# A change to a kernel

A Trainium2 kernel in raw Bass. Each change is traced through the code before it is run; then its result is given, and at the end why.

## The inputs

From the reference program:

~~~python
kernel_name = 'mk_sandwich_d1_jaxref_r8_1c7572'
~~~

The reference program's inputs, by name, type and shape:

~~~text
L0_attn_hidden_states: float32 [2, 1024, 128]
L0_attn_W_basis: float32 [64, 128]
L0_attn_W_v: float32 [128, 128]
L0_attn_b_v: float32 [128]
L0_attn_W_o: float32 [128, 128]
L0_attn_b_o: float32 [128]
L0_ffn_gate_w: float32 [64, 128]
L0_ffn_gate_bias: float32 [64]
L0_ffn_Wg: float32 [64, 88, 128]
L0_ffn_Wu: float32 [64, 88, 128]
L0_ffn_Wd: float32 [64, 128, 88]
L0_ffn_Sg: float32 [176, 128]
L0_ffn_Su: float32 [176, 128]
L0_ffn_Sd: float32 [128, 176]
~~~

## The kernel

This version passes the check below. Parts that the changes do not touch are left out, as marked.

~~~python
from contextlib import ExitStack
import numpy as np
import concourse.bass as bass
from concourse import mybir
F32 = mybir.dt.float32
F32R = mybir.dt.float32r
ACT = mybir.ActivationFunctionType
ALU = mybir.AluOpType
AX = mybir.AxisListType
P = 128
EXPERTS = 64
GROUPS = 8
TOP_GROUPS = 4
ROUTED_SCALE = 2.5
EPS = 1e-5
MASKED = -1e30
TAKEN = -3e38
PACK = 8
PER_CHUNK = P // PACK
def build(nc, x, w_basis_t, w_v_t, b_v, w_o_t, b_o, gate_w_t, gate_bias, w_experts, w_shared_up,
          w_shared_down, out):
    batches, seq, C = x.shape
    R = w_basis_t.shape[1]
    TILES = batches * seq // P
    QUADS = TILES // 4
    QPB = seq // 512
    TPB = seq // P
    ROUNDS, SETS = w_experts.shape[0], w_experts.shape[1]
    SHARED, _, TWO_S = w_shared_up.shape
    SROWS = TWO_S // 2
    SCALE = 1.0 / float(R) ** 0.5
    E = EXPERTS
    GE = E // GROUPS
# ... lines 34 to 36 left out
    with ExitStack() as ctx:
        def sb(name, shape, dt=F32):
            return ctx.enter_context(nc.sbuf_tensor(name, shape, dt))
        def sem(name):
            return ctx.enter_context(nc.semaphore(name))
        ps = ctx.enter_context(nc.psum_tensor("ps", [P, 8, 512], F32))
        ident = sb("ident", [P, P])
        mask_rows = sb("mask_rows", [P, P])
        mask_cols = sb("mask_cols", [P, P])
        lower = sb("lower", [P, GROUPS, GROUPS])
        wb_sb = sb("wb_sb", [P, R])
        wv_sb = sb("wv_sb", [P, P])
        wo_sb = sb("wo_sb", [P, P])
        gw_sb = sb("gw_sb", [P, E])
# ... lines 51 to 53 left out
        x_sb = sb("x_sb", [P, TILES, C])
        x1_sb = sb("x1_sb", [P, TILES, C])
        stats = sb("stats", [P, 4, 6])
        mv = sb("mv", [P, 4, 2])
        rstd = sb("rstd", [P, 4])
        var_e = sb("var_e", [P, 4])
        minus_half = sb("minus_half", [P, 4])
        xn = sb("xn", [P, 2, 4, C])
        xn_t = sb("xn_t", [P, 2, 512])
        lat_k = sb("lat_k", [R + 1, TILES * P])
        lat_q = sb("lat_q", [R + 1, TILES * P])
        v_t = sb("v_t", [P, 2, 512])
        vals = sb("vals", [P, TILES, C + 4])
        neg_max = sb("neg_max", [P, TILES])
        arena = sb("arena", [P, 2 * TPB * 512])
        exp_t = arena[:, :].rearrange("p (k j n) -> p k j n", k=2, j=TPB)
        half = TPB * 512
# ... lines 71 to 75 left out
        att = sb("att", [P, 2, 4, C])
        xn2 = sb("xn2", [P, 4, C])
# ... lines 78 to 101 left out
        w_raw = sb("w_raw", [P, SETS, 3 * P])
        w_hi = sb("w_hi", [P, SETS, 3 * P], F32R)
        w_lo = sb("w_lo", [P, SETS, 3 * P], F32R)
        hid = sb("hid", [P, 2, 512])
        hid_hi = sb("hid_hi", [P, 2, 512], F32R)
        hid_lo = sb("hid_lo", [P, 2, 512], F32R)
        s_x = [sem(f"x_loaded{q}") for q in range(QUADS)]
        s_w = sem("small_weights_loaded")
        s_const = sem("constants_made")
        s_pool = sem("pool_step")
        s_dve = sem("dve_step")
        s_act = sem("act_step")
        s_var = sem("variance_ready")
        s_rstd = sem("rstd_ready")
        s_xn = sem("xn_ready")
        s_xn_tp = sem("xn_transposed_psum")
        s_xn_t = sem("xn_t_ready")
        s_lat = sem("latent_psum")
        s_lat_k = sem("lat_k_ready")
        s_lat_q = sem("lat_q_ready")
        s_vtp = sem("v_t_psum")
        s_vt = sem("v_t_ready")
        s_vp = sem("vals_psum")
        s_v = sem("vals_ready")
        s_rows = sem("score_rows_psum")
        s_max = sem("row_max_ready")
        s_mrow = sem("max_row_psum")
        s_qmax = sem("lat_q_max_ready")
        s_cols = sem("score_cols_psum")
        s_diag = sem("diagonal_masked")
        s_exp = sem("exp_ready")
        s_pv = sem("att_psum")
        s_att = sem("att_ready")
        s_xn2 = sem("xn2_ready")
        s_x2p = sem("x2_t_psum")
        s_x2 = sem("x2_t_ready")
        s_xhi = sem("x_hi_ready")
        s_xlo = sem("x_lo_ready")
        s_lg = sem("logits_psum")
        s_sc = sem("scores_ready")
# ... lines 142 to 160 left out
        s_yp = sem("y_psum")
        s_y = sem("y_ready")
        s_out = sem("out_stored")
        W_LOADS = 7
        def A(q):
            return [("A", q, r) for r in range(4)]
        def B(q):
            return [("M", q, 0)] + [("B", q, j) for j in range(4 * (q % QPB) + 4)]
        def one(names):
            return [(n[0], int(n[1]), h) for n in names.split() for h in range(1 + (n[0] == "C"))]
        def mix(long, short):
            out_, k = [], 0
            for n, st in enumerate(long):
                out_.append(st)
                while k < len(short) and (k + 1) * len(long) <= (n + 1) * len(short):
                    out_.append(short[k])
                    k += 1
            return out_ + short[k:]
        ORDER = (one("P0 P1") + A(0) + one("P2") + mix(B(0), A(1)) + one("P3") + mix(B(1), A(2))
                 + one("C0 D0 E0") + mix(B(2), A(3)) + one("C1 D1 H0 E1") + B(3)
                 + one("C2 D2 G0 H1 E2 C3 D3 G1 H2 E3 G2 H3 G3"))
        def keys_of(q):
            return 4 * (q % QPB) + 4
        def cols_before(q):
            return sum(keys_of(k) for k in range(q))
        def stage_before(at, kinds):
            found = [st for st in ORDER[:at] if st[0] in kinds]
            return found[-1] if found else None
        STEPS0 = 4 * SHARED
        PER_ROUND = 4 * SETS
        ALL_STEPS = STEPS0 + ROUNDS * PER_ROUND
        LAG = 2
        AHEAD = 2
        WD = 2 * P
        def later(s, n):
            return not isinstance(s, int) or s >= n
        block = ctx.enter_context(nc.Block())
        @block.sync
        def _(sp):
            sp.dma_start(x_sb[:, 0:4, :], x_tiles[:, 0:4, :]).then_inc(s_x[0], 16)
            sp.dma_start(wb_sb[:], w_basis_t).then_inc(s_w, 16)
            sp.dma_start(wv_sb[:], w_v_t).then_inc(s_w, 16)
            sp.dma_start(wo_sb[:], w_o_t).then_inc(s_w, 16)
            sp.dma_start(bv_sb[:], b_v).then_inc(s_w, 16)
            sp.dma_start(bo_sb[:], b_o.to_broadcast([P, C])).then_inc(s_w, 16)
            sp.dma_start(gw_sb[:], gate_w_t).then_inc(s_w, 16)
            sp.dma_start(gb_sb[:], gate_bias.to_broadcast([P, E])).then_inc(s_w, 16)
            for q in range(1, QUADS):
                sp.dma_start(x_sb[:, 4 * q:4 * q + 4, :],
                             x_tiles[:, 4 * q:4 * q + 4, :]).then_inc(s_x[q], 16)
            for c in range(SHARED):
                sp.dma_start(sh_raw[:, c, 0:2 * SROWS], w_shared_up[c]).then_inc(s_shl, 16)
                sp.dma_start(sh_raw[0:SROWS, c, WD:WD + P], w_shared_down[c]).then_inc(s_shl, 16)
            for c in range(SETS):
                sp.dma_start(w_raw[:, c, :], w_experts[0, c]).then_inc(s_wl[c], 16)
            with sp.Fori(0, ROUNDS - 1) as r:
                for c in range(SETS):
                    sp.wait_ge(s_whi, r * SETS + (c + 1))
                    sp.wait_ge(s_wlo, r * SETS + (c + 1))
                    sp.dma_start(w_raw[:, c, :], w_experts[r + 1, c]).then_inc(s_wl[c], 16)
            for q in range(QUADS):
                sp.wait_ge(s_y, q + 1)
                sp.dma_start(out_tiles[:, 4 * q:4 * q + 4, :],
                             x_sb[:, 4 * q:4 * q + 4, :]).then_inc(s_out, 16)
            sp.wait_ge(s_out, 16 * QUADS)
        @block.gpsimd
        def _(pool):
            g = nc.gpsimd
            steps = [0]
            def link(ins):
                steps[0] += 1
                ins.then_inc(s_pool, 1)
                pool.wait_ge(s_pool, steps[0])
            g.memset(ident[:], 0.0)
            g.memset(minus_half[:], -0.5)
            g.memset(mask_rows[:], 0.0)
            g.memset(mask_cols[:], 0.0)
            g.memset(lower[:], 0.0)
            g.memset(hid[:], 0.0)
            link(g.memset(vals[:, :, C:C + 4], 1.0))
            link(g.memset(lat_k[R:R + 1, :], 1.0))
            g.affine_select(out=ident[:], in_=ident[:], compare_op=ALU.not_equal, fill=1.0, base=0,
                            pattern=[[-1, P]], channel_multiplier=1)
            g.affine_select(out=mask_rows[:], in_=mask_rows[:], compare_op=ALU.is_ge, fill=MASKED,
                            base=0, pattern=[[-1, P]], channel_multiplier=1)
            g.affine_select(out=mask_cols[:], in_=mask_cols[:], compare_op=ALU.is_ge, fill=MASKED,
                            base=0, pattern=[[1, P]], channel_multiplier=-1)
            g.affine_select(out=lower[:], in_=lower[:], compare_op=ALU.is_ge, fill=1.0, base=0,
                            pattern=[[-1, GROUPS], [1, GROUPS]],
                            channel_multiplier=0).then_inc(s_const, 1)
            def low_part(q):
                pool.wait_ge(s_x2, q + 1)
                pool.wait_ge(s_xhi, q + 1)
                g.tensor_tensor(x_lo[:, 512 * q:512 * q + 512], x2_t[:, :], x_hi[:, 512 * q:512 * q + 512],
                                ALU.subtract).then_inc(s_xlo, 1)
            def inv_sqrt(n):
                pool.wait_ge(s_var, n + 1)
                link(g.tensor_scalar(var_e[:], mv[:, :, 1], EPS, None, ALU.add))
                g.tensor_tensor(rstd[:], var_e[:], minus_half[:], ALU.pow).then_inc(s_rstd, 1)
            norms = 0
            for what, q, _ in ORDER:
                for _ in range({"P": 1, "D": 2}.get(what, 0)):
                    inv_sqrt(norms)
                    norms += 1
                if what == "M":
                    pool.wait_ge(s_lat_k, q + 1)
                    g.tensor_copy(lat_q[0:R, 512 * q:512 * q + 512],
                                  lat_k[0:R, 512 * q:512 * q + 512]).then_inc(s_lat_q, 1)
                elif what == "E":
                    low_part(q)
            def hidden(k, s, rows=P):
                pool.wait_ge(s_gated, s + 1)
                pool.wait_ge(s_upw, s + 1)
                if later(s, 2):
                    pool.wait_ge(s_hlo, s - 1)
                g.tensor_tensor(hid[0:rows, k, :], gated[0:rows, k, :], up_w[0:rows, k, :],
                                ALU.mult).then_inc(s_hid, 1)
            for s in range(STEPS0):
                hidden(s % 2, s, SROWS)
            with pool.Fori(0, ROUNDS) as r:
                for k in range(PER_ROUND):
                    hidden(k % 2, r * PER_ROUND + (STEPS0 + k))
            for q in range(QUADS):
                inv_sqrt(norms + q)
        @block.scalar
        def _(act):
            a = nc.scalar
            def project(q):
                k = q % 2
                act.wait_ge(s_xn_tp, q + 1)
                if q >= 2:
                    act.wait_ge(s_vtp, q - 1)
                a.copy(xn_t[:, k, :], ps[:, 0, :]).then_inc(s_xn_t, 1)
                act.wait_ge(s_lat, q + 1)
                a.copy(lat_k[0:R, 512 * q:512 * q + 512], ps[0:R, 1, :]).then_inc(s_lat_k, 1)
                act.wait_ge(s_vtp, q + 1)
                act.wait_ge(s_w, 16 * W_LOADS)
                if q >= 2:
                    act.wait_ge(s_vp, q - 1)
                a.activation(v_t[:, k, :], ps[:, 0, :], ACT.Identity,
                             bias=bv_sb[:, 0:1]).then_inc(s_vt, 1)
                act.wait_ge(s_vp, q + 1)
                a.copy(vals[:, 4 * q:4 * q + 4, 0:C],
                       ps[:, 1, :].rearrange("p (t c) -> p t c", t=4)).then_inc(s_v, 1)
            def max_row(q):
                act.wait_ge(s_mrow, q + 1)
                a.copy(lat_q[R:R + 1, 512 * q:512 * q + 512],
                       ps[R:R + 1, 1, :]).then_inc(s_qmax, 1)
            def exp_cols(q, j):
                d = j - (keys_of(q) - 4)
                act.wait_ge(s_cols, cols_before(q) + j + 1)
                if d >= 0:
                    act.wait_ge(s_diag, 4 * q + d + 1)
                if q >= 2 and j == 0:
                    act.wait_ge(s_pv, 2 * q - 2)
                lo = P * max(d, 0)
                a.activation(exp_t[:, q % 2, j, lo:512],
                             ps[:, 4 + (cols_before(q) + j) % 2, lo:512], ACT.Exp,
                             scale=SCALE).then_inc(s_exp, 1)
            def expert_input(q):
                act.wait_ge(s_x2p, q + 1)
                if q >= 1:
                    act.wait_ge(s_lg, q)
                    act.wait_ge(s_xlo, q)
                a.copy(x2_t[:, :], ps[:, 0, :]).then_inc(s_x2, 1)
                a.copy(x_hi[:, 512 * q:512 * q + 512], ps[:, 0, :]).then_inc(s_xhi, 1)
                act.wait_ge(s_lg, q + 1)
                if q >= 2:
                    act.wait_ge(s_route, q - 1)
                a.activation(scores[:, q % 2].rearrange("p t e -> p (t e)"), ps[:, 1, 0:4 * E],
                             ACT.Sigmoid).then_inc(s_sc, 1)
            def repeat_route(q):
                act.wait_ge(s_route, q + 1)
                if q >= 1:
                    act.wait_ge(s_rtp, SETS * q)
                a.copy(route_x[:], route[:, :, :].unsqueeze(3).to_broadcast([P, 4, E, PACK])
                       ).then_inc(s_rx, 1)
            def keep_route(q):
                for g in range(SETS):
                    n = SETS * q + g
                    act.wait_ge(s_rtp, n + 1)
                    a.copy(route_w[:, g, 512 * q:512 * q + 512],
                           ps[:, 2 + n % 2, :]).then_inc(s_rw, 1)
            for what, q, n in ORDER:
                if what == "P":
                    project(q)
                elif what == "M":
                    max_row(q)
                elif what == "B":
                    exp_cols(q, n)
                elif what == "E":
                    expert_input(q)
                elif what == "H":
                    repeat_route(q)
                elif what == "G":
                    keep_route(q)
# ... lines 357 to 399 left out
        def _(dve):
            v = nc.vector
            steps = [0]
            def link(ins):
                steps[0] += 1
                ins.then_inc(s_dve, 1)
                dve.wait_ge(s_dve, steps[0])
            norms_done = [0]
            def norm(src, dst):
                for t in range(4):
                    ins = v.bn_stats(stats[:, t, :], src(t))
                link(ins)
                for t in range(4):
                    ins = v.bn_aggr(mv[:, t, :], stats[:, t, :])
                ins.then_inc(s_var, 1)
                norms_done[0] += 1
                dve.wait_ge(s_rstd, norms_done[0])
                for t in range(4):
                    ins = v.tensor_scalar(dst(t), src(t), mv[:, t, 0:1], rstd[:, t:t + 1],
                                          ALU.subtract, ALU.mult)
                return ins
            def flat(t3):
                return t3.rearrange("p a b -> p (a b)")
            def project(q):
                k = q % 2
                dve.wait_ge(s_x[q], 16)
                if q >= 2:
                    dve.wait_ge(s_xn_tp, q - 1)
                norm(lambda t: x_sb[:, 4 * q + t, :], lambda t: xn[:, k, t, :]).then_inc(s_xn, 1)
            def row_max(q, r):
                i = keys_of(q) - 4 + r
                first = 2 + (r % 2 if q % QPB == 0 else 0)
                rows = ps[:, first:4, :].rearrange("p a b -> p (a b)")
                if q == 0 and r == 0:
                    dve.wait_ge(s_const, 1)
                dve.wait_ge(s_rows, 4 * q + r + 1)
                link(v.tensor_tensor(rows[:, P * i:P * i + P], rows[:, P * i:P * i + P],
                                     mask_rows[:], ALU.add))
                v.tensor_reduce(neg_max[:, 4 * q + r:4 * q + r + 1], rows[:, 0:P * i + P],
                                AX.X, ALU.max, negate=True).then_inc(s_max, 1)
            def mask_diagonal(q, j):
                d = j - (keys_of(q) - 4)
                if d >= 0:
                    n = cols_before(q) + j
                    dve.wait_ge(s_cols, n + 1)
                    diag = ps[:, 4 + n % 2, P * d:P * d + P]
                    v.tensor_tensor(diag, diag, mask_cols[:], ALU.add).then_inc(s_diag, 1)
            def divide(q, h):
                dve.wait_ge(s_pv, 2 * q + h + 1)
                bank = ps[:, 6 + h, :].rearrange("p (t c) -> p t c", t=2)
                inv = row_sum_inv[:, 4 * q + 2 * h:4 * q + 2 * h + 2]
                link(v.reciprocal(inv, bank[:, :, C]))
                for t in range(2):
                    ins = v.scalar_tensor_tensor(
                        out=att[:, q % 2, 2 * h + t, :], in0=bank[:, t, 0:C],
                        scalar=inv[:, t:t + 1], in1=bo_sb[:], op0=ALU.mult, op1=ALU.add)
                ins.then_inc(s_att, 1)
            def norms(q):
                own = slice(4 * q, 4 * q + 4)
                dve.wait_ge(s_att, 2 * q + 2)
                if q >= 1:
                    dve.wait_ge(s_x2p, q)
                link(norm(lambda t: att[:, q % 2, t, :], lambda t: xn2[:, t, :]))
                link(v.tensor_tensor(flat(x1_sb[:, own, :]), flat(xn2[:, :, :]),
                                     flat(x_sb[:, own, :]), ALU.add))
                norm(lambda t: x1_sb[:, 4 * q + t, :], lambda t: xn2[:, t, :]).then_inc(s_xn2, 1)
            tt = v.tensor_tensor
            def choose_groups(q):
                k = q % 2
# ... lines 469 to 498 left out
            def choose_experts(q):
                k = q % 2
                for t in range(4):
                    ins = v.max(top8[:, t, :], masked[:, t, :])
                link(ins)
                for t in range(4):
                    ins = v.match_replace(left[:, t, :], top8[:, t, :], masked[:, t, :], TAKEN)
                link(ins)
                link(v.tensor_tensor(left[:], left[:], masked[:], ALU.not_equal))
                link(v.tensor_tensor(left[:], left[:], scores[:, k], ALU.mult))
                link(v.tensor_reduce(wsum[:], left[:], AX.X, ALU.add))
                link(v.tensor_scalar(wsum[:], wsum[:], 1e-20, None, ALU.add))
                link(v.reciprocal(winv[:], wsum[:]))
                link(v.tensor_scalar(winv[:], winv[:], ROUTED_SCALE, None, ALU.mult))
                if q >= 1:
                    dve.wait_ge(s_rx, q)
                v.tensor_tensor(route[:], left[:],
                                winv[:, :].unsqueeze(2).to_broadcast([P, 4, E]),
                                ALU.mult).then_inc(s_route, 1)
            for what, q, n in ORDER:
                if what == "P":
                    project(q)
                elif what == "A":
                    row_max(q, n)
                elif what == "B":
                    mask_diagonal(q, n)
                elif what == "C":
                    divide(q, n)
                elif what == "D":
                    norms(q)
                elif what == "H":
                    choose_groups(q)
                    choose_experts(q)
# ... lines 532 to 580 left out
            for q in range(QUADS):
                own = slice(4 * q, 4 * q + 4)
                dve.wait_ge(s_yp, q + 1)
                link(norm(lambda t: ps[:, q, P * t:P * t + P], lambda t: x_sb[:, 4 * q + t, :]))
                v.tensor_tensor(flat(x_sb[:, own, :]), flat(x_sb[:, own, :]),
                                flat(x1_sb[:, own, :]), ALU.add).then_inc(s_y, 1)
        @block.tensor
        def _(pe):
            t_ = nc.tensor
            def bank0_free(at):
                st = stage_before(at, "PE")
                if st:
                    pe.wait_ge({"P": s_vt, "E": s_xhi}[st[0]], st[1] + 1)
            def bank1_free(at):
                st = stage_before(at, "PME")
                if st:
                    pe.wait_ge({"P": s_v, "M": s_qmax, "E": s_sc}[st[0]], st[1] + 1)
            def project(q, at):
                k = q % 2
                bank0_free(at)
                pe.wait_ge(s_xn, q + 1)
                for t in range(4):
                    mm = t_.transpose(ps[:, 0, P * t:P * t + P], xn[:, k, t, :], ident[:])
                mm.then_inc(s_xn_tp, 1)
                pe.wait_ge(s_xn_t, q + 1)
                bank1_free(at)
                t_.matmul(ps[0:R, 1, :], wb_sb[:], xn_t[:, k, :], start=True,
                          stop=True).then_inc(s_lat, 1)
                t_.matmul(ps[:, 0, :], wv_sb[:], xn_t[:, k, :], start=True,
                          stop=True).then_inc(s_vtp, 1)
                pe.wait_ge(s_vt, q + 1)
                pe.wait_ge(s_lat_k, q + 1)
                for t in range(4):
                    mm = t_.matmul(ps[:, 1, P * t:P * t + P], v_t[:, k, P * t:P * t + P], wo_sb[:],
                                   start=True, stop=True)
                mm.then_inc(s_vp, 1)
            def score_rows(q, r):
                base = (q // QPB) * seq
                i = keys_of(q) - 4 + r
                free = 4 * q + r - (1 if q % QPB == 0 and r else 0)
                if free:
                    pe.wait_ge(s_max, free)
                pe.wait_ge(s_lat_k, q + 1)
                first = 2 + (r % 2 if q % QPB == 0 else 0)
                for lo in range(0, P * i + P, 512):
                    w = min(512, P * i + P - lo)
                    mm = t_.matmul(ps[:, first + lo // 512, 0:w],
                                   lat_k[0:R, 512 * q + P * r:512 * q + P * r + P],
                                   lat_k[0:R, base + lo:base + lo + w], start=True, stop=True)
                mm.then_inc(s_rows, 1)
            def max_row(q, at):
                bank1_free(at)
                pe.wait_ge(s_max, 4 * q + 4)
                for r in range(4):
                    mm = t_.matmul(ps[R:R + 1, 1, P * r:P * r + P],
                                   neg_max[:, 4 * q + r:4 * q + r + 1], ident[:], start=True,
                                   stop=True)
                mm.then_inc(s_mrow, 1)
            def score_cols(q, j):
                base = (q // QPB) * seq
                n = cols_before(q) + j
                lo = P * max(j - (keys_of(q) - 4), 0)
                pe.wait_ge(s_lat_q, q + 1)
                pe.wait_ge(s_qmax, q + 1)
                if n >= 2:
                    pe.wait_ge(s_exp, n - 1)
                t_.matmul(ps[:, 4 + n % 2, lo:512], lat_k[:, base + P * j:base + P * j + P],
                          lat_q[:, 512 * q + lo:512 * q + 512], start=True,
                          stop=True).then_inc(s_cols, 1)
            def weigh_values(q, h):
                pe.wait_ge(s_v, q + 1)
                pe.wait_ge(s_exp, cols_before(q) + keys_of(q))
                if q >= 1:
                    pe.wait_ge(s_att, 2 * q - 1 + h)
                for r in (2 * h, 2 * h + 1):
                    i = keys_of(q) - 4 + r
                    for j in range(i + 1):
                        mm = t_.matmul(ps[:, 6 + h, 256 * (r % 2):256 * (r % 2) + C + 1],
                                       exp_t[:, q % 2, j, P * r:P * r + P],
                                       vals[:, (q // QPB) * TPB + j, 0:C + 1], start=(j == 0),
                                       stop=(j == i))
                mm.then_inc(s_pv, 1)
            def expert_input(q, at):
                bank0_free(at)
                pe.wait_ge(s_xn2, q + 1)
                for t in range(4):
                    mm = t_.transpose(ps[:, 0, P * t:P * t + P], xn2[:, t, :], ident[:])
                mm.then_inc(s_x2p, 1)
                bank1_free(at)
                pe.wait_ge(s_x2, q + 1)
                for t in range(4):
                    mm = t_.matmul(ps[:, 1, E * t:E * t + E], x2_t[:, P * t:P * t + P], gw_sb[:],
                                   start=True, stop=True)
                mm.then_inc(s_lg, 1)
# ... lines 675 to 689 left out
            pe.wait_ge(s_w, 16 * W_LOADS)
            for at, (what, q, n) in enumerate(ORDER):
                if what == "P":
                    project(q, at)
                elif what == "A":
                    score_rows(q, n)
                elif what == "M":
                    max_row(q, at)
                elif what == "B":
                    score_cols(q, n)
                elif what == "C":
                    weigh_values(q, n)
                elif what == "E":
                    expert_input(q, at)
                elif what == "G":
# ... lines 705 to 766 left out
def kernel(L0_attn_hidden_states, L0_attn_W_basis, L0_attn_W_v, L0_attn_b_v, L0_attn_W_o,
# ... lines 768 to 771 left out
    E, I, H = L0_ffn_Wg.shape
# ... lines 773 to 794 left out
    args = [nc.dram_tensor(f"in_{k}", a.shape, F32, kind="ExternalInput").ap()
            for k, a in arrays.items()]
    out = nc.dram_tensor("out", arrays["x"].shape, F32, kind="ExternalOutput").ap()
# ... lines 798 to 801 left out
~~~

## The check

Each version is built for the chip and then run in the instruction-level simulator with its race detector on. The run must end, and the outputs must be finite and agree with the reference within bounds. A version can fail by a data race, a semaphore race, a deadlock, NaN or inf, wrong values, a read of memory that it has not written, or a refusal by the build. The simulator fills memory that was never written with NaN and refuses most reads of bytes that still belong to an earlier tile.

## Change 1, to the kernel above

~~~diff
--- before.py
+++ after.py
@@ -41,10 +41,15 @@
             return ctx.enter_context(nc.semaphore(name))
         ps = ctx.enter_context(nc.psum_tensor("ps", [P, 8, 512], F32))
         ident = sb("ident", [P, P])
-        mask_rows = sb("mask_rows", [P, P])
-        mask_cols = sb("mask_cols", [P, P])
+        ident_r = sb("ident_r", [P, P], F32R)
+        mask_f = sb("mask_f", [P, 2, P])
+        masks = sb("masks", [P, 2, P], F32R)
+        mask_rows = masks[:, 0, :]
+        mask_cols = masks[:, 1, :]
+        pick_f = sb("pick_f", [P, P])
+        pick = sb("pick", [P, P], F32R)
         lower = sb("lower", [P, GROUPS, GROUPS])
-        wb_sb = sb("wb_sb", [P, R])
+        wb_sb = sb("wb_sb", [P, 2 * R])
         wv_sb = sb("wv_sb", [P, P])
         wo_sb = sb("wo_sb", [P, P])
         gw_sb = sb("gw_sb", [P, E])
@@ -60,8 +65,10 @@
         minus_half = sb("minus_half", [P, 4])
         xn = sb("xn", [P, 2, 4, C])
         xn_t = sb("xn_t", [P, 2, 512])
-        lat_k = sb("lat_k", [R + 1, TILES * P])
-        lat_q = sb("lat_q", [R + 1, TILES * P])
+        lat_hi = sb("lat_hi", [P, TILES * P], F32R)
+        lat_lo = sb("lat_lo", [P, TILES * P], F32R)
+        lat_hl = sb("lat_hl", [P, TILES * P], F32R)
+        neg_max_t = sb("neg_max_t", [P, 2, 512], F32R)
         v_t = sb("v_t", [P, 2, 512])
         vals = sb("vals", [P, TILES, C + 4])
         neg_max = sb("neg_max", [P, TILES])
@@ -102,9 +109,9 @@
         w_raw = sb("w_raw", [P, SETS, 3 * P])
         w_hi = sb("w_hi", [P, SETS, 3 * P], F32R)
         w_lo = sb("w_lo", [P, SETS, 3 * P], F32R)
-        hid = sb("hid", [P, 2, 512])
-        hid_hi = sb("hid_hi", [P, 2, 512], F32R)
-        hid_lo = sb("hid_lo", [P, 2, 512], F32R)
+        hid = arena[:, 0:1024].rearrange("p (k n) -> p k n", k=2)
+        hid_hi = lat_hl[:, 0:1024].rearrange("p (k n) -> p k n", k=2)
+        hid_lo = lat_hl[:, 1024:2048].rearrange("p (k n) -> p k n", k=2)
         s_x = [sem(f"x_loaded{q}") for q in range(QUADS)]
         s_w = sem("small_weights_loaded")
         s_const = sem("constants_made")
@@ -117,8 +124,8 @@
         s_xn_tp = sem("xn_transposed_psum")
         s_xn_t = sem("xn_t_ready")
         s_lat = sem("latent_psum")
-        s_lat_k = sem("lat_k_ready")
-        s_lat_q = sem("lat_q_ready")
+        s_lhi = sem("lat_hi_ready")
+        s_llo = sem("lat_lo_ready")
         s_vtp = sem("v_t_psum")
         s_vt = sem("v_t_ready")
         s_vp = sem("vals_psum")
@@ -126,12 +133,13 @@
         s_rows = sem("score_rows_psum")
         s_max = sem("row_max_ready")
         s_mrow = sem("max_row_psum")
-        s_qmax = sem("lat_q_max_ready")
+        s_mhi = sem("neg_max_hi_ready")
+        s_mlo = sem("neg_max_t_ready")
         s_cols = sem("score_cols_psum")
-        s_diag = sem("diagonal_masked")
         s_exp = sem("exp_ready")
         s_pv = sem("att_psum")
         s_att = sem("att_ready")
+        s_x1 = sem("x1_ready")
         s_xn2 = sem("xn2_ready")
         s_x2p = sem("x2_t_psum")
         s_x2 = sem("x2_t_ready")
@@ -161,7 +169,7 @@
         s_yp = sem("y_psum")
         s_y = sem("y_ready")
         s_out = sem("out_stored")
-        W_LOADS = 7
+        W_LOADS = 8
         def A(q):
             return [("A", q, r) for r in range(4)]
         def B(q):
@@ -176,9 +184,10 @@
                     out_.append(short[k])
                     k += 1
             return out_ + short[k:]
-        ORDER = (one("P0 P1") + A(0) + one("P2") + mix(B(0), A(1)) + one("P3") + mix(B(1), A(2))
-                 + one("C0 D0 E0") + mix(B(2), A(3)) + one("C1 D1 H0 E1") + B(3)
-                 + one("C2 D2 G0 H1 E2 C3 D3 G1 H2 E3 G2 H3 G3"))
+        ORDER = (one("P0 P1 Q0 P2 Q1 V0") + A(0) + one("P3 Q2 V1") + mix(B(0), A(1))
+                 + one("Q3 V2") + one("C0") + mix(B(1), A(2)) + one("V3 D0 C1") + mix(B(2), A(3))
+                 + one("E0 D1 C2") + B(3)
+                 + one("E1 H0 D2 C3 K0 E2 D3 G0 H1 E3 K1 G1 H2 K2 G2 H3 K3 G3"))
         def keys_of(q):
             return 4 * (q % QPB) + 4
         def cols_before(q):
@@ -198,7 +207,8 @@
         @block.sync
         def _(sp):
             sp.dma_start(x_sb[:, 0:4, :], x_tiles[:, 0:4, :]).then_inc(s_x[0], 16)
-            sp.dma_start(wb_sb[:], w_basis_t).then_inc(s_w, 16)
+            for half in range(2):
+                sp.dma_start(wb_sb[:, R * half:R * half + R], w_basis_t).then_inc(s_w, 16)
             sp.dma_start(wv_sb[:], w_v_t).then_inc(s_w, 16)
             sp.dma_start(wo_sb[:], w_o_t).then_inc(s_w, 16)
             sp.dma_start(bv_sb[:], b_v).then_inc(s_w, 16)
@@ -233,21 +243,24 @@
                 pool.wait_ge(s_pool, steps[0])
             g.memset(ident[:], 0.0)
             g.memset(minus_half[:], -0.5)
-            g.memset(mask_rows[:], 0.0)
-            g.memset(mask_cols[:], 0.0)
+            g.memset(mask_f[:], 0.0)
             g.memset(lower[:], 0.0)
-            g.memset(hid[:], 0.0)
+            g.memset(pick_f[:], 0.0)
             link(g.memset(vals[:, :, C:C + 4], 1.0))
-            link(g.memset(lat_k[R:R + 1, :], 1.0))
+            link(g.memset(pick_f[0:1, :], 1.0))
+            link(g.memset(pick_f[R:R + 1, :], 1.0))
             g.affine_select(out=ident[:], in_=ident[:], compare_op=ALU.not_equal, fill=1.0, base=0,
                             pattern=[[-1, P]], channel_multiplier=1)
-            g.affine_select(out=mask_rows[:], in_=mask_rows[:], compare_op=ALU.is_ge, fill=MASKED,
-                            base=0, pattern=[[-1, P]], channel_multiplier=1)
-            g.affine_select(out=mask_cols[:], in_=mask_cols[:], compare_op=ALU.is_ge, fill=MASKED,
-                            base=0, pattern=[[1, P]], channel_multiplier=-1)
-            g.affine_select(out=lower[:], in_=lower[:], compare_op=ALU.is_ge, fill=1.0, base=0,
-                            pattern=[[-1, GROUPS], [1, GROUPS]],
-                            channel_multiplier=0).then_inc(s_const, 1)
+            g.affine_select(out=mask_f[:, 0, :], in_=mask_f[:, 0, :], compare_op=ALU.is_ge,
+                            fill=MASKED, base=0, pattern=[[-1, P]], channel_multiplier=1)
+            g.affine_select(out=mask_f[:, 1, :], in_=mask_f[:, 1, :], compare_op=ALU.is_ge,
+                            fill=MASKED, base=0, pattern=[[1, P]], channel_multiplier=-1)
+            link(g.affine_select(out=lower[:], in_=lower[:], compare_op=ALU.is_ge, fill=1.0,
+                                 base=0, pattern=[[-1, GROUPS], [1, GROUPS]],
+                                 channel_multiplier=0))
+            g.tensor_copy(ident_r[:], ident[:])
+            g.tensor_copy(pick[:], pick_f[:])
+            g.tensor_copy(masks[:], mask_f[:]).then_inc(s_const, 1)
             def low_part(q):
                 pool.wait_ge(s_x2, q + 1)
                 pool.wait_ge(s_xhi, q + 1)
@@ -257,17 +270,36 @@
                 pool.wait_ge(s_var, n + 1)
                 link(g.tensor_scalar(var_e[:], mv[:, :, 1], EPS, None, ALU.add))
                 g.tensor_tensor(rstd[:], var_e[:], minus_half[:], ALU.pow).then_inc(s_rstd, 1)
+            def scale(n, src, dst):
+                inv_sqrt(n)
+                pool.wait_ge(s_rstd, n + 1)
+                for t in range(4):
+                    ins = g.tensor_scalar(dst(t), src(t), mv[:, t, 0:1], rstd[:, t:t + 1],
+                                          ALU.subtract, ALU.mult)
+                return ins
             norms = 0
             for what, q, _ in ORDER:
-                for _ in range({"P": 1, "D": 2}.get(what, 0)):
-                    inv_sqrt(norms)
+                if what == "P":
+                    if q >= 2:
+                        pool.wait_ge(s_xn_tp, q - 1)
+                    scale(norms, lambda t: x_sb[:, 4 * q + t, :],
+                          lambda t: xn[:, q % 2, t, :]).then_inc(s_xn, 1)
                     norms += 1
-                if what == "M":
-                    pool.wait_ge(s_lat_k, q + 1)
-                    g.tensor_copy(lat_q[0:R, 512 * q:512 * q + 512],
-                                  lat_k[0:R, 512 * q:512 * q + 512]).then_inc(s_lat_q, 1)
+                elif what == "D":
+                    own = slice(4 * q, 4 * q + 4)
+                    if q >= 1:
+                        pool.wait_ge(s_x2p, q)
+                    link(scale(norms, lambda t: att[:, q % 2, t, :], lambda t: xn2[:, t, :]))
+                    g.tensor_tensor(x1_sb[:, own, :], xn2[:, :, :], x_sb[:, own, :],
+                                    ALU.add).then_inc(s_x1, 1)
+                    pool.wait_ge(s_x1, q + 1)
+                    scale(norms + 1, lambda t: x1_sb[:, 4 * q + t, :],
+                          lambda t: xn2[:, t, :]).then_inc(s_xn2, 1)
+                    norms += 2
                 elif what == "E":
                     low_part(q)
+            pool.wait_ge(s_pv, 2 * QUADS)
+            link(g.memset(hid, 0.0))
             def hidden(k, s, rows=P):
                 pool.wait_ge(s_gated, s + 1)
                 pool.wait_ge(s_upw, s + 1)
@@ -285,32 +317,34 @@
         @block.scalar
         def _(act):
             a = nc.scalar
-            def project(q):
-                k = q % 2
+            def keep_xn_t(q):
                 act.wait_ge(s_xn_tp, q + 1)
                 if q >= 2:
                     act.wait_ge(s_vtp, q - 1)
-                a.copy(xn_t[:, k, :], ps[:, 0, :]).then_inc(s_xn_t, 1)
+                a.copy(xn_t[:, q % 2, :], ps[:, 0, :]).then_inc(s_xn_t, 1)
+            def keep_latent(q):
+                own = slice(512 * q, 512 * q + 512)
                 act.wait_ge(s_lat, q + 1)
-                a.copy(lat_k[0:R, 512 * q:512 * q + 512], ps[0:R, 1, :]).then_inc(s_lat_k, 1)
+                a.copy(lat_hi[:, own], ps[:, 1, :])
+                a.copy(lat_hl[0:R, own], ps[0:R, 1, :]).then_inc(s_lhi, 1)
                 act.wait_ge(s_vtp, q + 1)
                 act.wait_ge(s_w, 16 * W_LOADS)
                 if q >= 2:
                     act.wait_ge(s_vp, q - 1)
-                a.activation(v_t[:, k, :], ps[:, 0, :], ACT.Identity,
+                a.activation(v_t[:, q % 2, :], ps[:, 6, :], ACT.Identity,
                              bias=bv_sb[:, 0:1]).then_inc(s_vt, 1)
+            def keep_values(q):
                 act.wait_ge(s_vp, q + 1)
                 a.copy(vals[:, 4 * q:4 * q + 4, 0:C],
-                       ps[:, 1, :].rearrange("p (t c) -> p t c", t=4)).then_inc(s_v, 1)
+                       ps[:, 7, :].rearrange("p (t c) -> p t c", t=4)).then_inc(s_v, 1)
             def max_row(q):
                 act.wait_ge(s_mrow, q + 1)
-                a.copy(lat_q[R:R + 1, 512 * q:512 * q + 512],
-                       ps[R:R + 1, 1, :]).then_inc(s_qmax, 1)
+                if q >= 2:
+                    act.wait_ge(s_cols, cols_before(q - 1))
+                a.copy(neg_max_t[:, q % 2, :], ps[:, 1, :]).then_inc(s_mhi, 1)
             def exp_cols(q, j):
                 d = j - (keys_of(q) - 4)
                 act.wait_ge(s_cols, cols_before(q) + j + 1)
-                if d >= 0:
-                    act.wait_ge(s_diag, 4 * q + d + 1)
                 if q >= 2 and j == 0:
                     act.wait_ge(s_pv, 2 * q - 2)
                 lo = P * max(d, 0)
@@ -343,14 +377,18 @@
                            ps[:, 2 + n % 2, :]).then_inc(s_rw, 1)
             for what, q, n in ORDER:
                 if what == "P":
-                    project(q)
+                    keep_xn_t(q)
+                elif what == "Q":
+                    keep_latent(q)
+                elif what == "V":
+                    keep_values(q)
                 elif what == "M":
                     max_row(q)
                 elif what == "B":
                     exp_cols(q, n)
                 elif what == "E":
                     expert_input(q)
-                elif what == "H":
+                elif what == "K":
                     repeat_route(q)
                 elif what == "G":
                     keep_route(q)
@@ -404,46 +442,35 @@
                 steps[0] += 1
                 ins.then_inc(s_dve, 1)
                 dve.wait_ge(s_dve, steps[0])
-            norms_done = [0]
-            def norm(src, dst):
+            def statistics(src):
+                if norms_done[0]:
+                    dve.wait_ge(s_rstd, norms_done[0])
+                norms_done[0] += 1
                 for t in range(4):
                     ins = v.bn_stats(stats[:, t, :], src(t))
                 link(ins)
                 for t in range(4):
                     ins = v.bn_aggr(mv[:, t, :], stats[:, t, :])
                 ins.then_inc(s_var, 1)
-                norms_done[0] += 1
-                dve.wait_ge(s_rstd, norms_done[0])
-                for t in range(4):
-                    ins = v.tensor_scalar(dst(t), src(t), mv[:, t, 0:1], rstd[:, t:t + 1],
-                                          ALU.subtract, ALU.mult)
-                return ins
+            norms_done = [0]
             def flat(t3):
                 return t3.rearrange("p a b -> p (a b)")
-            def project(q):
-                k = q % 2
-                dve.wait_ge(s_x[q], 16)
-                if q >= 2:
-                    dve.wait_ge(s_xn_tp, q - 1)
-                norm(lambda t: x_sb[:, 4 * q + t, :], lambda t: xn[:, k, t, :]).then_inc(s_xn, 1)
+            def latent_lo(q):
+                own = slice(512 * q, 512 * q + 512)
+                dve.wait_ge(s_lhi, q + 1)
+                link(v.tensor_tensor(lat_lo[:, own], ps[:, 1, :], lat_hi[:, own], ALU.subtract))
+                v.tensor_copy(lat_hl[R:2 * R, own], lat_lo[R:2 * R, own]).then_inc(s_llo, 1)
             def row_max(q, r):
                 i = keys_of(q) - 4 + r
                 first = 2 + (r % 2 if q % QPB == 0 else 0)
                 rows = ps[:, first:4, :].rearrange("p a b -> p (a b)")
-                if q == 0 and r == 0:
-                    dve.wait_ge(s_const, 1)
                 dve.wait_ge(s_rows, 4 * q + r + 1)
-                link(v.tensor_tensor(rows[:, P * i:P * i + P], rows[:, P * i:P * i + P],
-                                     mask_rows[:], ALU.add))
                 v.tensor_reduce(neg_max[:, 4 * q + r:4 * q + r + 1], rows[:, 0:P * i + P],
                                 AX.X, ALU.max, negate=True).then_inc(s_max, 1)
-            def mask_diagonal(q, j):
-                d = j - (keys_of(q) - 4)
-                if d >= 0:
-                    n = cols_before(q) + j
-                    dve.wait_ge(s_cols, n + 1)
-                    diag = ps[:, 4 + n % 2, P * d:P * d + P]
-                    v.tensor_tensor(diag, diag, mask_cols[:], ALU.add).then_inc(s_diag, 1)
+            def max_row_lo(q):
+                dve.wait_ge(s_mhi, q + 1)
+                low = neg_max_t[R:P, q % 2, :]
+                v.tensor_tensor(low, ps[R:P, 1, :], low, ALU.subtract).then_inc(s_mlo, 1)
             def divide(q, h):
                 dve.wait_ge(s_pv, 2 * q + h + 1)
                 bank = ps[:, 6 + h, :].rearrange("p (t c) -> p t c", t=2)
@@ -454,15 +481,11 @@
                         out=att[:, q % 2, 2 * h + t, :], in0=bank[:, t, 0:C],
                         scalar=inv[:, t:t + 1], in1=bo_sb[:], op0=ALU.mult, op1=ALU.add)
                 ins.then_inc(s_att, 1)
-            def norms(q):
-                own = slice(4 * q, 4 * q + 4)
+            def norm_stats(q):
                 dve.wait_ge(s_att, 2 * q + 2)
-                if q >= 1:
-                    dve.wait_ge(s_x2p, q)
-                link(norm(lambda t: att[:, q % 2, t, :], lambda t: xn2[:, t, :]))
-                link(v.tensor_tensor(flat(x1_sb[:, own, :]), flat(xn2[:, :, :]),
-                                     flat(x_sb[:, own, :]), ALU.add))
-                norm(lambda t: x1_sb[:, 4 * q + t, :], lambda t: xn2[:, t, :]).then_inc(s_xn2, 1)
+                statistics(lambda t: att[:, q % 2, t, :])
+                dve.wait_ge(s_x1, q + 1)
+                statistics(lambda t: x1_sb[:, 4 * q + t, :])
             tt = v.tensor_tensor
             def choose_groups(q):
                 k = q % 2
@@ -515,17 +538,21 @@
                 v.tensor_tensor(route[:], left[:],
                                 winv[:, :].unsqueeze(2).to_broadcast([P, 4, E]),
                                 ALU.mult).then_inc(s_route, 1)
+            dve.wait_ge(s_w, 16 * W_LOADS)
             for what, q, n in ORDER:
                 if what == "P":
-                    project(q)
+                    dve.wait_ge(s_x[q], 16)
+                    statistics(lambda t: x_sb[:, 4 * q + t, :])
+                elif what == "Q":
+                    latent_lo(q)
                 elif what == "A":
                     row_max(q, n)
-                elif what == "B":
-                    mask_diagonal(q, n)
+                elif what == "M":
+                    max_row_lo(q)
                 elif what == "C":
                     divide(q, n)
                 elif what == "D":
-                    norms(q)
+                    norm_stats(q)
                 elif what == "H":
                     choose_groups(q)
                     choose_experts(q)
@@ -581,38 +608,45 @@
             for q in range(QUADS):
                 own = slice(4 * q, 4 * q + 4)
                 dve.wait_ge(s_yp, q + 1)
-                link(norm(lambda t: ps[:, q, P * t:P * t + P], lambda t: x_sb[:, 4 * q + t, :]))
+                statistics(lambda t: ps[:, q, P * t:P * t + P])
+                dve.wait_ge(s_rstd, norms_done[0])
+                for t in range(4):
+                    ins = v.tensor_scalar(x_sb[:, 4 * q + t, :], ps[:, q, P * t:P * t + P],
+                                          mv[:, t, 0:1], rstd[:, t:t + 1], ALU.subtract, ALU.mult)
+                link(ins)
                 v.tensor_tensor(flat(x_sb[:, own, :]), flat(x_sb[:, own, :]),
                                 flat(x1_sb[:, own, :]), ALU.add).then_inc(s_y, 1)
         @block.tensor
         def _(pe):
             t_ = nc.tensor
-            def bank0_free(at):
-                st = stage_before(at, "PE")
+            def bank_free(at, kinds, last):
+                st = stage_before(at, kinds)
                 if st:
-                    pe.wait_ge({"P": s_vt, "E": s_xhi}[st[0]], st[1] + 1)
+                    pe.wait_ge(last[st[0]], st[1] + 1)
+            def turn_xn(q, at):
+                bank_free(at, "PE", {"P": s_xn_t, "E": s_xhi})
+                pe.wait_ge(s_xn, q + 1)
+                for t in range(4):
+                    mm = t_.transpose(ps[:, 0, P * t:P * t + P], xn[:, q % 2, t, :], ident[:])
+                mm.then_inc(s_xn_tp, 1)
             def bank1_free(at):
-                st = stage_before(at, "PME")
-                if st:
-                    pe.wait_ge({"P": s_v, "M": s_qmax, "E": s_sc}[st[0]], st[1] + 1)
-            def project(q, at):
-                k = q % 2
-                bank0_free(at)
-                pe.wait_ge(s_xn, q + 1)
-                for t in range(4):
-                    mm = t_.transpose(ps[:, 0, P * t:P * t + P], xn[:, k, t, :], ident[:])
-                mm.then_inc(s_xn_tp, 1)
+                bank_free(at, "QME", {"Q": s_llo, "M": s_mlo, "E": s_sc})
+            def latent(q, at):
                 pe.wait_ge(s_xn_t, q + 1)
                 bank1_free(at)
-                t_.matmul(ps[0:R, 1, :], wb_sb[:], xn_t[:, k, :], start=True,
+                t_.matmul(ps[:, 1, :], wb_sb[:], xn_t[:, q % 2, :], start=True,
                           stop=True).then_inc(s_lat, 1)
-                t_.matmul(ps[:, 0, :], wv_sb[:], xn_t[:, k, :], start=True,
+                if q:
+                    pe.wait_ge(s_vt, q)
+                t_.matmul(ps[:, 6, :], wv_sb[:], xn_t[:, q % 2, :], start=True,
                           stop=True).then_inc(s_vtp, 1)
+            def values(q):
                 pe.wait_ge(s_vt, q + 1)
-                pe.wait_ge(s_lat_k, q + 1)
-                for t in range(4):
-                    mm = t_.matmul(ps[:, 1, P * t:P * t + P], v_t[:, k, P * t:P * t + P], wo_sb[:],
-                                   start=True, stop=True)
+                if q:
+                    pe.wait_ge(s_v, q)
+                for t in range(4):
+                    mm = t_.matmul(ps[:, 7, P * t:P * t + P], v_t[:, q % 2, P * t:P * t + P],
+                                   wo_sb[:], start=True, stop=True)
                 mm.then_inc(s_vp, 1)
             def score_rows(q, r):
                 base = (q // QPB) * seq
@@ -620,38 +654,52 @@
                 free = 4 * q + r - (1 if q % QPB == 0 and r else 0)
                 if free:
                     pe.wait_ge(s_max, free)
-                pe.wait_ge(s_lat_k, q + 1)
+                pe.wait_ge(s_llo, q + 1)
                 first = 2 + (r % 2 if q % QPB == 0 else 0)
+                own = lat_hl[:, 512 * q + P * r:512 * q + P * r + P]
                 for lo in range(0, P * i + P, 512):
                     w = min(512, P * i + P - lo)
-                    mm = t_.matmul(ps[:, first + lo // 512, 0:w],
-                                   lat_k[0:R, 512 * q + P * r:512 * q + P * r + P],
-                                   lat_k[0:R, base + lo:base + lo + w], start=True, stop=True)
+                    keys = slice(base + lo, base + lo + w)
+                    o = ps[:, first + lo // 512, :]
+                    t_.matmul(o[:, 0:w], own, lat_hi[:, keys], start=True, stop=False)
+                    mm = t_.matmul(o[:, 0:w], own, lat_lo[:, keys], start=False, stop=w < 512)
+                mm = t_.matmul(o[:, w - P:w], ident_r[:], mask_rows, start=False, stop=True,
+                               skip_group_check=True)
                 mm.then_inc(s_rows, 1)
             def max_row(q, at):
                 bank1_free(at)
                 pe.wait_ge(s_max, 4 * q + 4)
                 for r in range(4):
-                    mm = t_.matmul(ps[R:R + 1, 1, P * r:P * r + P],
-                                   neg_max[:, 4 * q + r:4 * q + r + 1], ident[:], start=True,
-                                   stop=True)
+                    mm = t_.matmul(ps[:, 1, P * r:P * r + P],
+                                   neg_max[:, 4 * q + r:4 * q + r + 1].to_broadcast([P, P]),
+                                   ident[:], start=True, stop=True)
                 mm.then_inc(s_mrow, 1)
             def score_cols(q, j):
                 base = (q // QPB) * seq
                 n = cols_before(q) + j
-                lo = P * max(j - (keys_of(q) - 4), 0)
-                pe.wait_ge(s_lat_q, q + 1)
-                pe.wait_ge(s_qmax, q + 1)
+                d = j - (keys_of(q) - 4)
+                lo = P * max(d, 0)
+                pe.wait_ge(s_mlo, q + 1)
                 if n >= 2:
                     pe.wait_ge(s_exp, n - 1)
-                t_.matmul(ps[:, 4 + n % 2, lo:512], lat_k[:, base + P * j:base + P * j + P],
-                          lat_q[:, 512 * q + lo:512 * q + 512], start=True,
-                          stop=True).then_inc(s_cols, 1)
+                o = ps[:, 4 + n % 2, lo:512]
+                keys = lat_hl[:, base + P * j:base + P * j + P]
+                cols = slice(512 * q + lo, 512 * q + 512)
+                t_.matmul(o, keys, lat_hi[:, cols], start=True, stop=False)
+                t_.matmul(o, keys, lat_lo[:, cols], start=False, stop=False)
+                mm = t_.matmul(o, pick[:], neg_max_t[:, q % 2, lo:512], start=False, stop=d < 0)
+                if d >= 0:
+                    mm = t_.matmul(ps[:, 4 + n % 2, lo:lo + P], ident_r[:], mask_cols,
+                                   start=False, stop=True, skip_group_check=True)
+                mm.then_inc(s_cols, 1)
             def weigh_values(q, h):
                 pe.wait_ge(s_v, q + 1)
                 pe.wait_ge(s_exp, cols_before(q) + keys_of(q))
                 if q >= 1:
                     pe.wait_ge(s_att, 2 * q - 1 + h)
+                else:
+                    pe.wait_ge(s_vt, QUADS)
+                    pe.wait_ge(s_v, QUADS)
                 for r in (2 * h, 2 * h + 1):
                     i = keys_of(q) - 4 + r
                     for j in range(i + 1):
@@ -661,7 +709,7 @@
                                        stop=(j == i))
                 mm.then_inc(s_pv, 1)
             def expert_input(q, at):
-                bank0_free(at)
+                bank_free(at, "PE", {"P": s_xn_t, "E": s_xhi})
                 pe.wait_ge(s_xn2, q + 1)
                 for t in range(4):
                     mm = t_.transpose(ps[:, 0, P * t:P * t + P], xn2[:, t, :], ident[:])
@@ -690,7 +738,11 @@
             pe.wait_ge(s_w, 16 * W_LOADS)
             for at, (what, q, n) in enumerate(ORDER):
                 if what == "P":
-                    project(q, at)
+                    turn_xn(q, at)
+                elif what == "Q":
+                    latent(q, at)
+                elif what == "V":
+                    values(q)
                 elif what == "A":
                     score_rows(q, n)
                 elif what == "M":
~~~

### Trace

1. Hunks in order.
- Buffers: masks become F32R views of `masks`. `ident_r`, `pick` and `pick_f` are new. `wb_sb` is [P, 2R]. `lat_k`/`lat_q` become `lat_hi`, `lat_lo`, `lat_hl` and `neg_max_t`. `hid` becomes a view of `arena`, and `hid_hi`/`hid_lo` become views of `lat_hl`.
- Semaphores: `s_lhi`, `s_llo`, `s_mhi`, `s_mlo`, `s_x1` are added. `s_lat_k`, `s_lat_q`, `s_qmax`, `s_diag` are removed. `W_LOADS` is 8.
- `ORDER`: new kinds Q, V, K, and the stages are moved.
- SP: two loads of `w_basis_t`.
- Pool: constants are rebuilt. `scale` now normalises on Pool, reading `mv` and `rstd`. `hid` is cleared late.
- Scalar: `project` is split over banks 0, 1, 6, 7, and `max_row` copies all partitions.
- Vector: `norm` becomes `statistics`. `latent_lo` and `max_row_lo` are added, and the mask additions and their `s_const` wait are removed.
- Tensor: stages are split, hi/lo products are used, masks are added by matmul, and `weigh_values` gains waits for q = 0.

2. Does the weight count match? The loads on `s_w` are wb twice, wv, wo, bv, bo, gw, gb, which is 8, so 128 is reached. `half` is local to the SP function. This closes by the `for half in range(2)` loop.

3. Are the constants ready before PE reads them? Pool writes `ident` and `mask_f`, links on `lower`, then copies to `ident_r`, `pick`, `masks`. `pick_f` is cleared ahead of the first `link`, and its rows 0 and R are set after it. PE first reads `ident` after `pe.wait_ge(s_xn, q + 1)`, whose increment comes from a later Pool instruction. An individual Q7 core takes its share of instructions in order, and completion joins all eight, so the later increment covers the copies. This closes by `.then_inc(s_xn, 1)`.

4. Who writes `x_sb` before Pool reads it? DVE waits `s_x[q]` and then increments `s_var`. Pool waits `s_var` at n + 1 in `inv_sqrt`. That is an ordered chain.

5. Who protects `mv` and `rstd` now that Pool reads them late? The Pool lines for P0 are `g.tensor_tensor(rstd[:], ...).then_inc(s_rstd, 1)`, then `pool.wait_ge(s_rstd, n + 1)`, then four `g.tensor_scalar(dst(t), src(t), mv[:, t, 0:1], rstd[:, t:t + 1], ...)`. So `s_rstd` becomes 1 before the four reads of `mv`.
The DVE lines for P1, with norms_done = 1, are `dve.wait_ge(s_x[q], 16)`, `dve.wait_ge(s_rstd, 1)`, four `bn_stats`, link, then four `v.bn_aggr(mv[:, t, :], ...)`.
The only Pool event waited on is `s_rstd` = 1, and the reads come after that event.

6. Does another wait order those reads against the `bn_aggr` writes? `s_xn` is the increment that follows the reads, and DVE does not wait on it. `s_x[1]` comes from a DMA. The link on `s_dve` is DVE's own. `mv` is [P, 4, 2] with no second slot. In the `ORDER` stages `rstd` is safe, because Pool alone writes and reads it, and the link in `inv_sqrt` waits for Pool's earlier reads before the next write. For `mv`, the read by Pool for norm 0 and the write by DVE for norm 1 have no ordering. The engines run independently, as the Trainium skill's architecture page states, so an issue distance is no order.

7. Middle trip: is P2 different? DVE at P2 waits `s_rstd` ≥ 2 and may overwrite `mv` while Pool's `scale(1)` reads it. Here too nothing intervenes. At D, the second statistics wait on `s_x1`, which follows the first scale, so that inner pair is ordered. After the second statistics of D0 the next user waits only on `s_rstd` again. In the tail loop DVE itself applies the scale, so only the `s_rstd` wait is needed there. The fault stands at P0/P1.

8. Latent stage: does bank 1 stay ordered? PE writes it and increments `s_lat`. Scalar copies twice, then increments `s_lhi`. DVE waits `s_lhi`, subtracts, links, copies R:2R and increments `s_llo`. PE's `bank1_free` waits on `s_llo`. Scalar's reads finish before DVE's, so both engines are off the bank. This closes.

9. Banks 6 and 7: `latent` waits `s_vt` ≥ q before rewriting bank 6, and `values` waits `s_v` ≥ q before bank 7. Both close on those waits. The attention stage reuses both banks, hence the new waits.

10. Can these waits in `weigh_values` be met? For q = 0: `pe.wait_ge(s_vt, QUADS)` and `pe.wait_ge(s_v, QUADS)`. `ORDER` names quads 0 to 3, so QUADS = 4. `s_vt` reaches 4 from Q3, which stands before C0. `s_v` gets its increment from `keep_values(q)` after `s_vp` ≥ q + 1, and `s_vp` comes from PE's `values(q)`.
`ORDER` reads `one("Q3 V2") + one("C0") + mix(B(1), A(2)) + one("V3 D0 C1")`. At C0 PE has issued V0, V1, V2, so `s_v` can reach only 3. V3 is behind C0 in PE's own stream. PE therefore stops at C0 for ever.

11. Which comes first? The deadlock lies at C0, after all of P0 to P3. The `mv` conflict lies at P0/P1, the first two entries of `ORDER`, and all its instructions execute before PE stalls.

12. Remaining places. `score_cols`: the hi and lo products plus the `pick` row are in one group, and `neg_max_t` is ready by `s_mlo`. `pick` rows 0 and R add the hi and the low part, as partitions R to P hold the residual. `score_rows`: the mask covers the last P columns of the last chunk, which is the diagonal. `max_row` on Scalar waits on `s_cols` before reusing a slot of `neg_max_t`. The `hid` clear waits for the last `s_pv`, after the readers of `exp_t`. The writers of `hid_hi`/`hid_lo` are left out. SBUF growth is a few KiB (about 28 KiB of new latents against about 28 KiB freed).

13. Weighing. Two faults follow from the printed lines: an unordered `mv` read and write between Pool and DVE at the second norm, and a wait on `s_v` = 4 that PE can never pass. Both hold on every schedule, and the first is met much earlier. With the race detector on, the forecast is a data race on `mv`. The deadlock at C0 would be the outcome only if the race were not reported during the run.

Verdict before the run: it fails with a data race (chance of passing: 2 in 100).

### Result

The version failed with a data race.

~~~text
RaceCondition: Single-core race (core 0)
WRITE(mv) without proper synchronization with prior op READ(mv) which is Pool instruction #23, but this WRITE is only synchronized with Pool instructions through #22.
Prior Instruction I-162 :  PL TensorScalarPtr wait:S[rstd_ready]>=1 out=[dt.float32@xn_set:[[1024, 128], [1, 128]]] in=[dt.float32@x_sb_set:[[2048, 128], [1, 128]], dt.float32@mv_set:[[8, 128], [1, 1]], dt.float32@rstd_set:[[4, 128], [1, 1]]] op0=AluOpType.subtract reverse0=False op1=AluOpType.mult reverse1=False apply_transpose=False is_tensor_scalar_addr=False is_scalar_tensor_tensor=False is_tensor_tensor_scan=False negate_second_output=False 
Current Instruction I-999 : DVE BNStatsAggregate wait:S[dve_step]>=2 out=[dt.float32@mv_set:[[8, 128], [1, 2]]] in=[dt.float32@stats_set:[[24, 128], [1, 6]]] 
  Fil
~~~

## Trying a fix

Steps 5 to 7 found the race: Pool #23, I-162, still reads `mv` after `s_rstd` = 1, while DVE's I-999 `bn_aggr` knows Pool only through #22. The first statistics of every D and the tail share it. Step 10's `s_v` = 4 wait at C0 is mended too.

~~~diff
--- before.py
+++ after.py
@@ -186,5 +186,5 @@
             return out_ + short[k:]
         ORDER = (one("P0 P1 Q0 P2 Q1 V0") + A(0) + one("P3 Q2 V1") + mix(B(0), A(1))
-                 + one("Q3 V2") + one("C0") + mix(B(1), A(2)) + one("V3 D0 C1") + mix(B(2), A(3))
+                 + one("Q3 V2 V3") + one("C0") + mix(B(1), A(2)) + one("D0 C1") + mix(B(2), A(3))
                  + one("E0 D1 C2") + B(3)
                  + one("E1 H0 D2 C3 K0 E2 D3 G0 H1 E3 K1 G1 H2 K2 G2 H3 K3 G3"))
@@ -484,4 +484,8 @@
             def norm_stats(q):
                 dve.wait_ge(s_att, 2 * q + 2)
+                if q:
+                    dve.wait_ge(s_xn2, q)
+                else:
+                    dve.wait_ge(s_xn, QUADS)
                 statistics(lambda t: att[:, q % 2, t, :])
                 dve.wait_ge(s_x1, q + 1)
@@ -543,4 +547,6 @@
                 if what == "P":
                     dve.wait_ge(s_x[q], 16)
+                    if q:
+                        dve.wait_ge(s_xn, q)
                     statistics(lambda t: x_sb[:, 4 * q + t, :])
                 elif what == "Q":
@@ -609,4 +615,5 @@
                 own = slice(4 * q, 4 * q + 4)
                 dve.wait_ge(s_yp, q + 1)
+                dve.wait_ge(s_xn2, QUADS)
                 statistics(lambda t: ps[:, q, P * t:P * t + P])
                 dve.wait_ge(s_rstd, norms_done[0])
~~~

Each new wait counts the increment after Pool's last scaling reads of `mv` before that norm; inside D the existing `s_x1` wait does so. Pool reaches those increments without needing the waiting DVE stage. With V3 ahead of C0, `s_v` can reach 4, and bank 7 is finished with values before attention takes it. The main risk is a second fault in left-out lines, such as the writers of `hid_hi` or other views of `arena`. Chance of passing: 77 in 100.

The patched version stopped with an error in the simulator.

~~~text
RuntimeError: Attempt to read from psum tensor ps but that data is in the middle of an accumulation group. 
~~~

### A second try, on top of the first

The first fault no longer shows: the run passed beyond the race and ended at a read of `ps` inside an open accumulation group. The message names no instruction. In `score_rows` the `lat_lo` product has `stop=w < 512`, so a full chunk stays open. The mask product then carries `stop=True` over only the last P = 128 of 512 columns, and a full chunk that is not the last gets no mask at all. `row_max` reads all of these columns. In `score_cols` the `pick` product has `stop=d < 0`; at d = 0 the mask covers 128 columns of 512, at d = 1 128 of 384, while `exp_cols` reads `lo:512`. The repair tried here is to close every column that is read. Ending the full-width product with `stop=True` does that at both places; the mask already follows a closed product where w < 512.

~~~diff
--- before.py
+++ after.py
@@ -670,5 +670,5 @@
                     o = ps[:, first + lo // 512, :]
                     t_.matmul(o[:, 0:w], own, lat_hi[:, keys], start=True, stop=False)
-                    mm = t_.matmul(o[:, 0:w], own, lat_lo[:, keys], start=False, stop=w < 512)
+                    mm = t_.matmul(o[:, 0:w], own, lat_lo[:, keys], start=False, stop=True)
                 mm = t_.matmul(o[:, w - P:w], ident_r[:], mask_rows, start=False, stop=True,
                                skip_group_check=True)
@@ -695,5 +695,5 @@
                 t_.matmul(o, keys, lat_hi[:, cols], start=True, stop=False)
                 t_.matmul(o, keys, lat_lo[:, cols], start=False, stop=False)
-                mm = t_.matmul(o, pick[:], neg_max_t[:, q % 2, lo:512], start=False, stop=d < 0)
+                mm = t_.matmul(o, pick[:], neg_max_t[:, q % 2, lo:512], start=False, stop=True)
                 if d >= 0:
                     mm = t_.matmul(ps[:, 4 + n % 2, lo:lo + P], ident_r[:], mask_cols,
~~~

Every column read by `row_max` and `exp_cols` is now closed by a product that covers it. The mask still adds, since `stop` leaves the written-bits set, and `s_rows` and `s_cols` still come from the last product, so no reader sees an unmasked score. The risk is that a mask after a closed group is treated differently than `skip_group_check=True` suggests, or that a later fault lies in left-out lines. Chance of passing: 77 in 100.

The patched version passed the check.

The pass confirms race, deadlock and open-group repairs together, none alone and not on a chip. The `mv` waits cure the race; V3 ahead of C0 lets `s_v` reach 4. The `stop` flags meet the simulator's rule, with the same sums on trn2. "The first statistics of every D and the tail share it" is false: `s_pv` covers D0, and `s_yp` the tail, through PE's `s_xn` and `s_xn2` waits. Their new waits are redundant, and so are those at P2 and P3; the waits at P1, D1, D2 and D3 have no such cover in the printed lines.

## Why change 1 failed

A buffer that another engine reads may be rewritten only when a wait, direct or through other engines, orders the write after the last read. The Trainium skill's architecture page calls unsynchronised engines sharing memory a real hazard. Before the change, DVE itself applied mean and `rstd` inside `norm`, and the link after the next `bn_stats` made DVE wait for those reads before the next `bn_aggr`. A chip could normalise quad 0 with quad 1's mean (not run).

The rule for the deadlock is that an engine's wait must not need an increment that depends on a later stage of its own stream.

The rule for the third fault is the simulator's: a PSUM column may not be read while the simulator holds it to be in the middle of an accumulation group; here ending the full-width products with `stop=True` closes the columns. By the Trainium skill's PSUM page, the last-matmul flag has no observable effect on trn2, and a synchronised read of a partial sum is allowed. This fault is therefore one of the check, not of the values on a chip.

The trace in hindsight. Steps 5 and 6 decided the race, and step 10 the deadlock. No run showed the deadlock, because the first try removed it together with the race. The patched version keeps the wait and moves V3.

Step 9, "Both close on those waits", is false for V3 in its old place. Bank 7's last user there is C0, read by `divide`, and `s_v` ≥ 3 does not cover it. Order would have come through the `s_max` waits of A(2), since DVE's row maxima there follow `divide`. In the patched version V3 stands before C0.

Step 7, "Here too nothing intervenes", is false for P2. DVE's Q0 stands before P2 and waits on `s_lhi`, which follows `s_lat` from PE's `latent(0)`. PE reaches that only after `turn_xn(1)` has waited for `s_xn` ≥ 2, so Pool's `scale(1)` has finished its reads. Q1 covers P3 in the same way.

Step 7's "only the `s_rstd` wait is needed there" is also false for the first tail trip. The last Pool reader of `mv` is the second scaling in D3, which `s_rstd` does not follow. The order comes through `s_yp`, since PE waits for `s_xn2` ≥ 4 in E3 first.

Step 12 checked which columns the masks cover, but not whether every column read is closed. That was the fault which the second run showed. It also left the writers of `hid_hi`/`hid_lo` open.

To carry over. When the consumer of a shared single-slot buffer moves to another engine, check that some wait of the producer before its next write, directly or through other engines, follows the consumer's last read, and not only an earlier step of that consumer. When a narrower product is added to the end of a PSUM group, check also that no column read is left in the middle of an accumulation group; here the full-width product before the mask ends it with `stop=True`.
